# Earlier extra blocks, early gathers of two result planes with a rare-token fallback, and a new split of the final sum between TensorE and VectorE

A Trainium2 kernel in raw Bass, reviewed for correctness before it was run.

## The reference

~~~python
import numpy as np
import jax
import jax.numpy as jnp
def _softmax(x, axis=-1):
    return jax.nn.softmax(x, axis=axis)
def _gelu(x):
    return jax.nn.gelu(x, approximate=True)
def _silu(x):
    return jax.nn.silu(x)
def _sigmoid(x):
    return jax.nn.sigmoid(x)
def _layernorm(x, axis=-1, eps=1e-05):
    m = jnp.mean(x, axis=axis, keepdims=True)
    v = jnp.var(x, axis=axis, keepdims=True)
    return (x - m) / jnp.sqrt(v + eps)
def _scatter_add(tgt, idx, src, axis=0):
    return tgt.at[idx].add(src)
def _segment_sum(src, seg, n):
    return jax.ops.segment_sum(src, seg, n)
kernel_name = 'mk_sandwich_d1_jaxref_r8_67650f'
def setup_inputs(seed: int=0):
    np.random.seed(seed)
    _w = jnp.asarray
    def _L0_attn_setup():
        import jax, jax.numpy as jnp
        import numpy as np
        B, T, C = (4, 512, 256)
        key = jax.random.key(seed)
        k0, k1, k2, k3 = jax.random.split(key, 4)
        s = 0.02
        x = jax.random.normal(k0, (B, T, C), jnp.float32)
        W_act = jax.random.normal(k1, (C, 2 * C), jnp.float32) * s
        W_val = jax.random.normal(k2, (C, C), jnp.float32) * s
        W_rec = jax.random.normal(k3, (C, 2 * C), jnp.float32) * s
        return {'x': x, 'W_act': W_act, 'W_val': W_val, 'W_rec': W_rec}
    _L0_attn_in = _L0_attn_setup()
    def _L0_ffn_setup():
        import jax, jax.numpy as jnp
        import numpy as np
        B, S, H = (2, 64, 256)
        E, I, K = (64, 176, 6)
        NS = 2
        SH_I = I * NS
        key = jax.random.key(seed)
        ks = jax.random.split(key, 6)
        s = 0.02
        return {'hidden_states': jax.random.normal(ks[0], (B, S, H), jnp.float32), 'gate_w': jax.random.normal(ks[1], (E, H), jnp.float32) * s, 'experts_w1': jax.random.normal(ks[2], (E, I, H), jnp.float32) * s, 'experts_w2': jax.random.normal(ks[3], (E, H, I), jnp.float32) * s, 'shared_gate_up': jax.random.normal(ks[4], (2 * SH_I, H), jnp.float32) * s, 'shared_down': jax.random.normal(ks[5], (H, SH_I), jnp.float32) * s}
    _L0_ffn_in = _L0_ffn_setup()
    _d = {'L0_attn_x': _L0_attn_in['x'], 'L0_attn_W_act': _L0_attn_in['W_act'], 'L0_attn_W_val': _L0_attn_in['W_val'], 'L0_attn_W_rec': _L0_attn_in['W_rec'], 'L0_ffn_gate_w': _L0_ffn_in['gate_w'], 'L0_ffn_experts_w1': _L0_ffn_in['experts_w1'], 'L0_ffn_experts_w2': _L0_ffn_in['experts_w2'], 'L0_ffn_shared_gate_up': _L0_ffn_in['shared_gate_up'], 'L0_ffn_shared_down': _L0_ffn_in['shared_down']}
    _x0 = _d['L0_attn_x']
    _d['L0_attn_x'] = jax.random.normal(jax.random.fold_in(jax.random.key(seed), 1), (2, 512, 256), dtype=_x0.dtype)
    del _x0
    return _d
def reference(L0_attn_x, L0_attn_W_act, L0_attn_W_val, L0_attn_W_rec, L0_ffn_gate_w, L0_ffn_experts_w1, L0_ffn_experts_w2, L0_ffn_shared_gate_up, L0_ffn_shared_down):
    def _L0_attn_ref(x, W_act, W_val, W_rec):
        import jax, jax.numpy as jnp
        import numpy as np
        B, T, C = (4, 512, 256)
        Bx, Tx, Cx = x.shape
        shifted = jnp.concatenate([jnp.zeros_like(x[:, :1]), x[:, :-1]], axis=1)
        ct = jnp.concatenate([shifted, x], axis=-1)
        xv = jax.nn.sigmoid(jax.nn.relu(jnp.einsum('btk,ck->btc', ct, W_act)))
        z = xv.reshape(Bx, Tx, Cx // 2, 2)
        re, im = (z[..., 0], z[..., 1])
        mag = jnp.sqrt(re * re + im * im)
        m = jax.lax.cummax(mag, axis=1)
        re, im = (re / m, im / m)
        def cmul(a, b):
            ar, ai = a
            br, bi = b
            return (ar * br - ai * bi, ar * bi + ai * br)
        re_p, im_p = jax.lax.associative_scan(cmul, (re, im), axis=1)
        kv = jnp.stack([re_p, im_p], axis=-1).reshape(Bx, Tx, Cx)
        r = jax.nn.sigmoid(jax.nn.relu(jnp.einsum('btk,ck->btc', ct, W_rec)))
        return jnp.einsum('btk,ck->btc', kv, W_val) * r ** 4
    def _L0_ffn_ref(hidden_states, gate_w, experts_w1, experts_w2, shared_gate_up, shared_down):
        import jax, jax.numpy as jnp
        import numpy as np
        B, S, H = (2, 64, 256)
        E, I, K = (64, 176, 6)
        NS = 2
        SH_I = I * NS
        orig_shape = hidden_states.shape
        x = hidden_states.reshape(-1, orig_shape[-1])
        router_logits = x @ gate_w.T
        probs = jax.nn.softmax(router_logits, axis=-1)
        topk_w, topk_idx = jax.lax.top_k(probs, K)
        topk_w = topk_w / jnp.sum(topk_w, axis=-1, keepdims=True)
        combine = jnp.sum(jax.nn.one_hot(topk_idx, E, dtype=x.dtype) * topk_w[..., None], axis=1)
        h = jax.nn.silu(jnp.einsum('th,eih->tei', x, experts_w1))
        y = jnp.einsum('tei,ehi->teh', h, experts_w2)
        routed_out = jnp.einsum('teh,te->th', y, combine)
        gu = x @ shared_gate_up.T
        g, u = jnp.split(gu, 2, axis=-1)
        shared_out = jax.nn.silu(g) * u @ shared_down.T
        return (routed_out + shared_out).reshape(orig_shape)
    x = L0_attn_x
    x = x + _layernorm(_L0_attn_ref(_layernorm(x, axis=-1), L0_attn_W_act, L0_attn_W_val, L0_attn_W_rec), axis=-1)
    x = x + _layernorm(_L0_ffn_ref(_layernorm(x, axis=-1), L0_ffn_gate_w, L0_ffn_experts_w1, L0_ffn_experts_w2, L0_ffn_shared_gate_up, L0_ffn_shared_down), axis=-1)
    return x
_drawn_inputs = setup_inputs
def setup_inputs(seed=0):
    import zlib
    import numpy as np
    out = dict(_drawn_inputs(seed))
    spreads = {}
    factors = {}
    for name, (base, spread) in spreads.items():
        noise = np.random.default_rng([zlib.crc32(name.encode()), seed]).standard_normal(out[name].shape)
        drawn = base * np.exp(spread * noise) if base else spread * noise
        out[name] = jnp.asarray(drawn.astype(out[name].dtype))
    for name, factor in factors.items():
        out[name] = (out[name] * factor).astype(out[name].dtype)
    return out
~~~

## The kernel before

This version passed the check below.

Parts that the change does not touch are left out, as marked.

~~~python
from contextlib import ExitStack
import concourse.bass as bass
from concourse import mybir
F32 = mybir.dt.float32
BF16 = mybir.dt.bfloat16
I32 = mybir.dt.int32
U32 = mybir.dt.uint32
U16 = mybir.dt.uint16
ALU = mybir.AluOpType
ACT = mybir.ActivationFunctionType
AX = mybir.AxisListType
P = 128
EPS = 1e-5
TOPK = 6
EXTRA = 2
RING = 8
SPAN = 1024
def moe_block(nc, x, w_act, w_rec, w_val, gate, pairs, w12, w2b, sgu, sd_a, sd_b, out):
    NTOK, C = x.shape
    NT = NTOK // P
    B = 2
    T = NTOK // B
    TB = T // P
    KC = C // P
    E = gate.shape[2]
    I = (w12.shape[2] - C) // KC
    IR = I - P
    HALF = 64
    PK = 2 * P + HALF + IR
    PW2 = KC * PK
    PW = pairs.shape[2]
    IS = sgu.shape[2] // 2
    SC = [(0, P), (P, P), (2 * P, IS - 2 * P)]
    NB = E + EXTRA
    NP = NB // 2
    X0 = E - 8
    W = C + E // 2
    YTRASH = TOPK * NTOK
    assert EXTRA == 2 and X0 % 2 == 0
    assert NT == 8 and KC == 2 and B == 2 and E % 2 == 0 and 0 < IR <= HALF and len(SC) == 3
    assert NTOK <= SPAN and PW == PW2 + 3 * C
    x_slots = nc.dram_tensor("x_slots", [E * SPAN + 2 * EXTRA * P, W], F32).ap()
    y_rows = nc.dram_tensor("y_rows", [YTRASH + (8 + EXTRA) * P, C], F32).ap()
    with ExitStack() as ctx:
        def sb(name, shape, dt=F32):
            return ctx.enter_context(nc.sbuf_tensor(name, shape, dt))
        def sem(name):
            return ctx.enter_context(nc.semaphore(name))
        bank = [ctx.enter_context(nc.psum_tensor(f"bank{i}", [P, 512], F32)) for i in range(8)]
# ... lines 50 to 64 left out
        sda_sb = sb("sda_sb", [P, 2, C])
        sdb_sb = sb("sdb_sb", [SC[2][1], C])
        x_sb = sb("x_sb", [P, NT, C])
        work = sb("work", [P, NT, C])
        work2 = sb("work2", [P, NT, C])
        early = sb("early", [P, 8 * W])
        xnT = early[:, 0:KC * B * (T + 1)].rearrange("p (k b t) -> p k b t", k=KC, b=B)
        xg = early[:].rearrange("p (n w) -> p n w", n=8)
        zbuf = sb("zbuf", [P, 2 * B * T])
        Z = zbuf[:].rearrange("p (m b t) -> p m b t", m=2, b=B)
        yS = zbuf[:].rearrange("p (n d) -> p n d", n=8)
        rows = sb("rows", [P, NT, W])
        w_all = sb("w_all", [P, 2 * RING, PW])
        w_flat = w_all[:].rearrange("p j w -> p (j w)")
        LOW = TOPK // 2
        ya = [w_flat[:, NT * C * n:NT * C * (n + 1)].rearrange("p (c d) -> p c d", c=NT) for n in range(TOPK)]
        yb = w_flat[:, 0:2 * NT * C].rearrange("p (k c d) -> p k c d", k=2, c=NT)
        def scan_part(n, k):
            at = RING * PW + B * T * n
            return w_flat[:, at:at + B * T].rearrange("p (k t) -> p k t", k=k)
        hidT = sb("hidT", [P, 3, NTOK])
        hid_flat = hidT[:].rearrange("p a t -> p (a t)")
        diag = hidT[:].rearrange("p a t -> p (a t)").rearrange("p (c k t) -> p c k t", c=NT, k=LOW)
        empty_rows = hidT[:].rearrange("p a t -> p (a t)")[:, 0:8 * W].rearrange("p (n w) -> p n w", n=8)
        r4 = sb("r4", [P, NT, C])
        r4_flat = r4[:].rearrange("p c d -> p (c d)")
        prob, cw = (r4_flat[:, NT * E * n:NT * E * (n + 1)].rearrange("p (c e) -> p c e", c=NT) for n in range(2))
# ... lines 92 to 187 left out
        count_read = sem("count_read")
        slot_done = sem("slot_done")
        pos_done = sem("pos_done")
        init_done = sem("init_done")
        y_zero = sem("y_zero")
        sent_first = [[sem(f"sent_first{u}_{p}") for p in range(3)] for u in range(2)]
        sent = [[sem(f"sent{k}_{p}") for p in range(2)] for k in range(TOPK)]
        token_done = sem("token_done")
        ext_done = sem("ext_done")
        gu_ps = sem("gu_ps")
        gu_sil = sem("gu_sil")
        gu_mul = sem("gu_mul")
        dn_ps = sem("dn_ps")
        dn_cp = sem("dn_cp")
        xg_in = [sem(f"xg_in{j}") for j in range(8)]
        w_ld = [sem(f"w_ld{j}") for j in range(2 * RING)]
        w_ext = [sem(f"w_ext{n}") for n in range(EXTRA)]
        ext_fill = sem("ext_fill")
        xz_in = [sem(f"xz_in{n}") for n in range(EXTRA)]
# ... lines 207 to 224 left out
        o_y_ps = sem("o_y_ps")
        o_y = sem("o_y")
        def scattered(s):
            return 16 * (s // 8 + 1)
        UNIT = (range(0, TB), range(TB, TB + 2), range(TB + 2, NT))
        def is_extra(s):
            return X0 <= s < X0 + EXTRA
        def expert(s):
            return s if s < X0 else s - EXTRA
        def home(q):
            return q % (2 * RING)
        def loaded(q):
            return 16 * (1 + (q >= 2 * RING))
        QUADS = (2, 26)
        LATE = 4
        LOOP_AT = 7
        EXTRA_AT = 18
        in_loop = range(2 * RING, E // 2)
        assert LATE * PW >= 4 * B * T and 8 * W + T <= 3 * NTOK
        UP = (1, 2, 4, 8)
        assert T % (2 * UP[-1]) == 0
        def parts(scratch, n):
            return tuple(scratch[:, k, 0:2 * n].rearrange("p (m n) -> p m n", m=2) for k in range(2))
        def factors(b, first, end, dist, scratch):
            n = (end - 1 - first) // (2 * dist) + 1
            return (Z[:, :, b, first:end:2 * dist], Z[:, :, b, first - dist:end - dist:2 * dist],
                    parts(scratch, n))
        CUT = 13 * T // 16
        def in_work(c):
            return work[:, c, :]
        def in_x(c):
            return x_sb[:, c, :]
        def in_sum(c):
            return sum_b[c // 2][:, C * (c % 2):C * (c % 2) + C]
        def in_row(c):
# ... lines 260 to 262 left out
        def _(sp):
# ... lines 264 to 282 left out
            def load_rows(s):
                sp.dma_start(xg[:, s % 8, :], x_slots[SPAN * s:SPAN * s + P, :]).then_inc(xg_in[s % 8], 16)
            for q in (*range(RING), *range(RING + LATE, 2 * RING)):
                load_pair(q)
# ... lines 287 to 289 left out
            for p in range(3):
                sp.wait_ge(sent_first[0][p], 16 * TOPK * TB // 3)
                sp.wait_ge(sent_first[1][p], 16 * TOPK * 2 // 3)
            for s in range(8):
                if s < TOPK:
                    for p in range(2):
                        sp.wait_ge(sent[TOPK - 1 - s][p], 16)
                load_rows(s)
            def extra_rows(n):
# ... lines 299 to 305 left out
                to_k = wx[:, 0:PW2].rearrange("p (k i) -> p k i", k=KC)
                sp.dma_start(to_k[:, :, P * n:P * n + P], by_k[:, :, 0:P]).then_inc(w_ext[n], 16)
                sp.dma_start(to_k[:, :, 2 * P + HALF * n:2 * P + HALF * n + IR], by_k[:, :, P:I]).then_inc(w_ext[n], 16)
            def extra_second(n, e):
                one = w12[bass.ds(e, 1)].rearrange("e p n -> p (e n)")
                sp.dma_start(wx[:, PW2 + C * n:PW2 + C * n + C], one[:, KC * I:KC * I + C]).then_inc(w_ext[n], 16)
                sp.dma_start(wx[HALF * n:HALF * n + IR, PW2 + 2 * C:PW],
                             w2b[bass.ds(e, 1)].rearrange("e p n -> p (e n)")).then_inc(w_ext[n], 16)
            for s in range(E - 8):
                sp.wait_ge(token_done, s // 2 + 1)
                load_rows(s + 8)
                for n in range(EXTRA):
                    if s == EXTRA_AT + 8 * n:
                        extra_rows(n)
                    elif s == EXTRA_AT + 8 * n + 2:
                        e = extra_expert(n)
                        extra_first(n, e)
                    elif s == EXTRA_AT + 8 * n + 4:
                        extra_second(n, e)
                n = (s - LOOP_AT) // 3
                if s >= LOOP_AT and (s - LOOP_AT) % 3 == 0 and n < len(in_loop):
                    q = in_loop[n]
                    sp.wait_ge(y_ps, q - 2 * RING + 1)
                    load_pair(q)
            with sp.If(sp.value_load(ext_i[0:1, 2 * EXTRA:2 * EXTRA + 1], min_val=0, max_val=1)):
                sp.wait_ge(y_ps, NP)
                for s in range(NB - 8, NB):
                    sp.wait_ge(scat[s % 8], scattered(s))
                for k in range(TOPK):
                    sp.dma_start(yr[:, k], zeros[:].unsqueeze(1).to_broadcast([P, NT, C])).then_inc(y_zero, 16)
                sp.wait_ge(y_zero, 16 * TOPK)
                with sp.Fori(0, E) as e:
                    sp.wait_ge(o_y, e * NT + 1)
                    sp.dma_start(ow12, w12[bass.ds(e, 1)].rearrange("e p n -> p (e n)")).then_inc(o_ld, 16)
                    sp.dma_start(ow2b, w2b[bass.ds(e, 1)].rearrange("e p n -> p (e n)")).then_inc(o_ld, 16)
            for s in range(NB - TOPK - 8, NB - TOPK):
                sp.wait_ge(scat[s % 8], scattered(s))
            for k in range(TOPK)[::-1]:
                s = NB - 1 - k
                sp.wait_ge(scat[s % 8], scattered(s))
                if k >= 2:
                    sp.dma_start(ya[k], yr[:, k]).then_inc(ya_in[k], 16)
            for p in range(4):
                sp.dma_start(yb[:, :, 2 * p:2 * p + 2, :], yr[:, 0:2, 2 * p:2 * p + 2, :]).then_inc(yb_in[p], 16)
            outv = out.rearrange("(c p) d -> p c d", p=P)
            for k in range(4):
                sp.wait_ge(fin_dve, k + 1)
                sp.dma_start(outv[:, 2 * k:2 * k + 2, :], work[:, 2 * k:2 * k + 2, :]).then_inc(out_done, 16)
            sp.wait_ge(out_done, 64)
        @block.gpsimd
        def _(pool):
            pool.memset(ident[:], 0.0).then_inc(consts, 1)
            pool.wait_ge(consts, 1)
            pool.affine_select(out=ident[:], in_=ident[:], compare_op=ALU.not_equal, fill=1.0, base=0,
                               pattern=[[-1, P]], channel_multiplier=1).then_inc(consts, 1)
            pool.memset(half_one[:, 0:1], 0.5).then_inc(consts, 1)
            pool.memset(half_one[:, 1:2], 1.0).then_inc(consts, 1)
            pool.memset(zeros[:], 0.0).then_inc(consts, 1)
            pool.memset(ones[:], 1.0).then_inc(consts, 1)
            pool.wait_ge(consts, 6)
            pool.affine_select(out=tri[:], in_=ones[:], compare_op=ALU.is_gt, fill=0.0, base=0,
                               pattern=[[1, P]], channel_multiplier=-1).then_inc(consts, 1)
            pool.memset(xnT[:, :, :, 0:1], 0.0).then_inc(consts, 1)
            pool.iota(row_no[:], [[0, 1]], base=0, channel_multiplier=1,
                      allow_small_or_imprecise_dtypes=True).then_inc(consts, 1)
            pool.memset(empty_rows, 0.0).then_inc(consts, 1)
            pool.wait_ge(consts, 10)
            pool.iota(empty_rows[:, :, C:W].bitcast(U16), [[P, 8], [0, E]], base=YTRASH, channel_multiplier=1
                      ).then_inc(consts, 1)
            pool.iota(spare_no[:], [[P, EXTRA]], base=E * SPAN, channel_multiplier=0,
                      allow_small_or_imprecise_dtypes=True).then_inc(consts, 1)
            pool.iota(turn_no[:, 0:TB], [[TOPK * NTOK + 1, TB]], base=TOPK * NTOK, channel_multiplier=NT,
                      allow_small_or_imprecise_dtypes=True).then_inc(consts, 1)
            pool.iota(turn_no[:, TB:NT], [[2, 2], [TOPK * NTOK + 1, 2]], base=TOPK * NTOK + TB, channel_multiplier=NT,
                      allow_small_or_imprecise_dtypes=True).then_inc(consts, 1)
            pool.memset(below[:, :, E:E + 2], 2e38).then_inc(consts, 1)
            pool.iota(expert8[:], [[0, TB], [SPAN // P, E]], base=0, channel_multiplier=0,
                      allow_small_or_imprecise_dtypes=True).then_inc(consts, 1)
            pool.iota(ext_no[:], [[1, EXTRA], [0, E]], base=0, channel_multiplier=0,
                      allow_small_or_imprecise_dtypes=True).then_inc(consts, 1)
            pool.iota(ext_e[:], [[0, EXTRA], [1, E]], base=0, channel_multiplier=0,
                      allow_small_or_imprecise_dtypes=True).then_inc(consts, 1)
            steps = [0]
            def mark(ins):
                steps[0] += 1
                ins.then_inc(pool_chain, 1)
            def link(ins):
                mark(ins)
                pool.wait_ge(pool_chain, steps[0])
            def scale(b, t0):
                m, v = mag2[b][:, t0:], inv[b][:, t0:]
                pool.wait_ge(inv_act, b + 1)
# ... lines 398 to 403 left out
                link(pool.tensor_tensor(Z[:, :, b, t0:], Z[:, :, b, t0:],
                                        inv[b][:, t0:].unsqueeze(1).to_broadcast([P, 2, T - t0]), ALU.mult))
            def level(b, first, dist):
                hi, lo, (pr, pi) = factors(b, first, T, dist, prod_pool)
                n = hi.shape[2]
# ... lines 409 to 418 left out
            def send(u):
                pool.wait_ge(slot_done, u + 1)
                wide = len(UNIT[u])
                for n in range(TOPK * wide):
# ... lines 423 to 425 left out
                    if n >= 3 and u == 2:
                        pool.wait_ge(sent[TOPK - 1 - (n - 3) // 2][(n - 3) % 2], 16)
                    pool.indirect_dma_start(x_slots, bass.IndirectOffsetOnAxis(
                        ap=slot_i[:, c, k:k + 1], axis=0), rows[:, c, :], None
                        ).then_inc(sent_first[u][n % 3] if u < 2 else sent[k][n % 2], 16)
            pool.wait_ge(init_done, 16 * (E // 8 + 1))
            send(0)
            send(1)
            send(2)
            for s in range(NB):
                if s == 4:
# ... lines 437 to 442 left out
                    for n in range(EXTRA):
                        pool.indirect_dma_start(x_slots, bass.IndirectOffsetOnAxis(
                            ap=ext_r[:, n:n + 1], axis=0), xz[:, n, :], None).then_inc(ext_fill, 16)
                pool.wait_ge(y_done, s + 1)
                pool.wait_ge(token_done, s // 2 + 1)
# ... lines 448 to 450 left out
        def _(act):
# ... lines 452 to 454 left out
            def normalise(q, dst, src, c0, first=2, n=TB):
                act.wait_ge(rstd_done, q + 1)
                act.wait_ge(shift_done, q + 1)
                for c in range(c0 + first, c0 + n):
                    act.activation(dst(c), src(c), ACT.Identity, bias=shift[:, c:c + 1],
                                   scale=rstd[:, c:c + 1]).then_inc(norm_act, 1)
            def gate_z(b):
                for m in range(2):
                    n = 2 * b + m
                    act.wait_ge(z_ps, n + 1)
                    act.activation(Z[:, m, b, :], bank[4 + n][:], ACT.Tanh, scale=0.5).then_inc(z_th, 1)
                    act.wait_ge(z_th, n + 1)
                    act.activation(Z[:, m, b, :], Z[:, m, b, :], ACT.Relu).then_inc(z_relu, 1)
# ... lines 468 to 472 left out
            def gate_r(k):
                rk = r4[:, 2 * k:2 * k + 2, :]
                act.wait_ge(r_ps, k + 1)
                act.activation(rk, bank[k][:].rearrange("p (c d) -> p c d", c=2), ACT.Tanh, scale=0.5).then_inc(r_th, 1)
                act.wait_ge(r_th, k + 1)
                act.activation(rk, rk, ACT.Relu).then_inc(r_relu, 1)
                act.wait_ge(r_relu, k + 1)
                act.activation(rk, rk, ACT.Square, scale=0.5, bias=half_one[:, 0:1]).then_inc(r_sq, 1)
                act.wait_ge(r_sq, k + 1)
                act.activation(rk, rk, ACT.Square).then_inc(r4_done, 1)
            def gate_silu(n):
                rows = SC[n % 3][1]
                act.wait_ge(gu_ps, n + 1)
                if n >= 2:
                    act.wait_ge(gu_mul, n - 1)
                act.activation(gsil[0:rows, n % 2, :], bank[2 * (n % 2)][0:rows, :], ACT.Silu).then_inc(gu_sil, 1)
            def copy_down(k):
                act.wait_ge(dn_ps, k + 1)
                act.activation(work[:, 2 * k:2 * k + 2, :], dn_b[k][:].rearrange("p (c d) -> p c d", c=2),
                               ACT.Copy).then_inc(dn_cp, 1)
            def turned(u):
                first, n, w = UNIT[u][0], len(UNIT[u]), P * (UNIT[u][0] % TB)
# ... lines 495 to 500 left out
            for k in range(KC):
                act.wait_ge(xnT_ps, k + 1)
                act.activation(xnT[:, k, 0, 1:T + 1], bank[k][:], ACT.Copy).then_inc(xnT_act, 1)
            normalise(1, in_work, in_x, TB)
            act.wait_ge(consts, 4)
            gate_z(0)
            first_inv(0)
            act.wait_ge(xnT_ps, 4)
            act.activation(xnT[:, 1, 1, 1:T + 1], bank[3][:], ACT.Copy).then_inc(xnT_act, 1)
            gate_z(1)
            gate_r(0)
# ... lines 512 to 541 left out
            for t in range(NP):
# ... lines 543 to 545 left out
                    act.wait_ge(y_ps, t - 3)
                else:
                    act.wait_ge(consts, 18)
                act.activation(hT[:, u, :], h[:, 0:2 * P], ACT.Silu).then_inc(h_done, 1)
                act.activation(hT_r[0:HALF + IR, u, :], h[0:HALF + IR, 2 * P:3 * P], ACT.Silu).then_inc(h_done, 1)
                for s in (2 * t, 2 * t + 1):
                    if E // 2 <= s < E // 2 + LOW * NT:
                        c, k = divmod(s - E // 2, LOW)
                        act.wait_ge(wk_done, 1)
                        act.activation(diag[:, c, k, :], ident[:], ACT.Copy, scale=wk[:, c, k:k + 1]).then_inc(diag_done, 1)
            act.wait_ge(ext_done, 1)
            with act.If(act.value_load(ext_i[0:1, 2 * EXTRA:2 * EXTRA + 1], min_val=0, max_val=1)):
                act.wait_ge(y_ps, NP)
                with act.Fori(0, E * NT) as n:
                    act.wait_ge(o_h_ps, n + 1)
                    act.activation(hT[:, 0, 0:P], h_b[0][:, 0:P], ACT.Silu).then_inc(o_h, 1)
                    act.activation(hT_r[0:IR, 0, :], h_b[0][0:IR, P:2 * P], ACT.Silu).then_inc(o_h, 1)
            for p in range(4):
                first_rsqrt(8 + p, 2 * p, 2)
                normalise(8 + p, in_work, in_sum if p else in_work, 2 * p, first=0, n=2)
        @block.tensor
        def _(pe):
            WARM = 30
# ... lines 569 to 628 left out
            def rank(u):
                a, z = UNIT[u][0], UNIT[u][-1] + 1
                pe.wait_ge(mask_done, u + 1)
                pe.matmul(rank_b[:, E * a:E * z], tri[:], mask[:, a:z, :].rearrange("p c e -> p (c e)"),
                          start=True, stop=False)
                for t in range(1, z):
                    c0 = max(a, t)
                    pe.matmul(rank_b[:, E * c0:E * z], ones[:], mask[:, c0 - t:z - t, :].rearrange("p c e -> p (c e)"),
                              start=False, stop=False)
                pe.matmul(rank_b[:, E * a:E * z], ones[:], expert8[:, 0:z - a, :].rearrange("p c e -> p (c e)"),
                          start=False, stop=True).then_inc(rank_ps, 1)
            def counts():
                for t in range(NT):
                    mm = pe.matmul(count_b[:, 0:E], ones[:], mask[:, t, :], start=(t == 0), stop=(t == NT - 1))
                mm.then_inc(count_ps, 1)
            KEEP = 10
            def keep_warm(b, n):
                for _ in range(n):
                    pe.matmul(b[:], ident[:], attw[:, 0:2 * C], start=True, stop=True)
            pe.wait_ge(consts, 8)
            for _ in range(WARM):
                pe.transpose(bank[7][:, 0:P], ident[:], ident[:])
            pe.wait_ge(norm_dve, 2)
            pe.wait_ge(norm_act, 2)
            for mm in turn(0, in_work, bank[0:2]):
# ... lines 654 to 769 left out
            def turn_rows(t):
                if t >= 2:
                    pe.wait_ge(xT_done, t - 1)
                for i in range(2):
                    s = 2 * t + i
                    if is_extra(s):
                        pe.wait_ge(xz_in[s - X0], 16)
                    else:
                        pe.wait_ge(xg_in[expert(s) % 8], 16 * (expert(s) // 8 + 1))
# ... lines 779 to 783 left out
            pe.wait_ge(rank_read, 3)
            pe.wait_ge(count_read, 1)
            pe.wait_ge(dn_cp, 4)
            turn_rows(0)
# ... lines 788 to 807 left out
                    turn_rows(t + 1)
                main(t)
                rest(t)
                if t == QUADS[1]:
                    output(t - 2, t - 1)
                else:
                    output(t - 1)
            output(NP - 1)
            def add_rows(k, c, rows):
                return pe.matmul(in_sum(c), diag[:, c, k, :], rows, start=(k == 2 and c % 2 == 0),
                                 stop=(k == 0 and c == 1))
            pe.wait_ge(h_done, 2 * NP)
            for _ in range(KEEP):
                pe.matmul(h_b[0][:], ident[:], x2nT[:, 0, 0:T], start=True, stop=True)
            pe.wait_ge(ext_done, 1)
            with pe.If(pe.value_load(ext_i[0:1, 2 * EXTRA:2 * EXTRA + 1], min_val=0, max_val=1)):
                with pe.Fori(0, E) as e:
                    pe.wait_ge(o_ld, 32 * e + 32)
                    for c in range(NT):
                        for k in range(KC):
                            pe.matmul(h_b[0][:, 0:P], ow12[:, I * k:I * k + P], x2nT[:, k, P * c:P * c + P],
                                      start=(k == 0), stop=(k == KC - 1))
                        for k in range(KC):
                            mm = pe.matmul(h_b[0][0:IR, P:2 * P], ow12[:, I * k + P:I * k + I],
                                           x2nT[:, k, P * c:P * c + P], start=(k == 0), stop=(k == KC - 1))
                        mm.then_inc(o_h_ps, 1)
                        pe.wait_ge(o_h, 2 * NT * e + 2 * c + 2)
                        pe.wait_ge(o_y, NT * e + c + 1)
                        pe.matmul(y_b[0][:, 0:C], hT[:, 0, 0:P], ow12[:, KC * I:KC * I + C], start=True, stop=False)
                        pe.matmul(y_b[0][:, 0:C], hT_r[0:IR, 0, :], ow2b, start=False, stop=True).then_inc(o_y_ps, 1)
            pe.wait_ge(diag_done, LOW * NT)
            pe.wait_ge(xT_done, NP)
            pe.wait_ge(y_done, NB)
            pe.wait_ge(ya_in[LOW], 16)
            for _ in range(KEEP // 2):
                pe.matmul(h_b[0][:], ident[:], x2nT[:, 0, 0:T], start=True, stop=True)
            pe.wait_ge(ya_in[2], 16)
            for c in range(NT):
                add_rows(2, c, ya[2][:, c, :])
            for p in range(4):
                pe.wait_ge(yb_in[p], 16)
                for c in (2 * p, 2 * p + 1):
                    for k in (1, 0):
                        mm = add_rows(k, c, yb[:, k, c, :])
                if p:
                    pe.wait_ge(high_done, 1)
                    pe.matmul(in_sum(2 * p), ident[:], work[:, 2 * p, :], start=False, stop=False)
                    mm = pe.matmul(in_sum(2 * p + 1), ident[:], work[:, 2 * p + 1, :], start=False, stop=True)
                mm.then_inc(sum_ps, 1)
        @block.vector
        def _(dve):
            count = [0]
            def mark(ins):
                count[0] += 1
                ins.then_inc(d, 1)
            def settle():
                dve.wait_ge(d, count[0])
            def link(ins):
# ... lines 866 to 873 left out
            def variances(c0, n=TB):
                settle()
                cs = slice(c0, c0 + n)
                dve.tensor_scalar(ve[:, cs], mv[:, cs, 1], EPS, None, ALU.add).then_inc(var_done, 1)
            def sharpen(q, c0, n=TB):
                cs = slice(c0, c0 + n)
# ... lines 880 to 903 left out
            def multiply(hi, lo, room):
# ... lines 905 to 909 left out
                link(dve.tensor_tensor(hi[:, 1], pr[:, 1], pi[:, 1], ALU.add))
            def level(b, first, end, dist):
                multiply(*factors(b, first, end, dist, prod[b]))
            def scan_blocks(b):
# ... lines 914 to 919 left out
            def gate_up(n):
                half, rows = n // 3, SC[n % 3][1]
                dve.wait_ge(gu_sil, n + 1)
                dve.tensor_tensor(hidT[0:rows, n % 3, T * half:T * half + T], gsil[0:rows, n % 2, :],
                                  bank[2 * (n % 2) + 1][0:rows, :], ALU.mult).then_inc(gu_mul, 1)
            def residual(b):
                c0 = TB * b
# ... lines 927 to 961 left out
            def choose(h):
# ... lines 963 to 973 left out
                settle()
                dve.tensor_scalar(mask[:, at, :], left[:, at, 0:E], 2.5e38, None, ALU.is_gt).then_inc(mask_done, 1)
                dve.wait_ge(mask_done, h + 1)
                link(dve.tensor_tensor_scan(prob[:, at, :].rearrange("p c e -> p (c e)"),
# ... lines 978 to 985 left out
                dve.wait_ge(mask_done, h + 1)
                dve.scalar_tensor_tensor(key[:, at, :], rk[:, at, :], 1.0, mask[:, at, :], ALU.add, ALU.mult
                                         ).then_inc(rank_read, 1)
                dve.wait_ge(rank_read, h + 1)
                for c in cs:
                    mark(dve.max(topk[:, c, :], key[:, c, :]))
                settle()
                dve.tensor_scalar(slot_i[:, at, 0:TOPK], topk[:, at, 0:TOPK], -1.0, None, ALU.add
                                  ).then_inc(slot_done, 1)
            def weigh(n):
                every = [P, NT, E]
                k = (n - 4) // 3
                if n == 0:
                    dve.wait_ge(lg_exp, 1)
                    link(dve.tensor_tensor(cw, prob, mask[:], ALU.mult))
                elif n == 1:
                    link(dve.tensor_reduce(wsum[:], cw, AX.X, ALU.add))
                elif n == 2:
                    link(dve.reciprocal(wnorm[:], wsum[:]))
# ... lines 1005 to 1010 left out
                elif k < TOPK - 1:
                    link(dve.tensor_reduce(wk[:, :, k], prob, AX.X, ALU.add))
                else:
                    dve.tensor_reduce(wk[:, :, k], prob, AX.X, ALU.add).then_inc(wk_done, 1)
            shape = [P, EXTRA, E]
            before_b, upto_b = before[:].unsqueeze(1).to_broadcast(shape), upto[:].unsqueeze(1).to_broadcast(shape)
            count_all = total[:].unsqueeze(1).to_broadcast(shape)
            def count_blocks():
                dve.wait_ge(count_ps, 1)
                dve.tensor_copy(total[:], count_b[:, 0:E]).then_inc(count_read, 1)
                dve.wait_ge(count_read, 1)
                link(dve.tensor_scalar(full_i[:], total[:], float(P - 1), None, ALU.add))
                link(dve.tensor_scalar(full_i[:], full_i[:], 7, None, ALU.arith_shift_right))
                link(dve.tensor_scalar(full[:], full_i[:], -1.0, 0.0, ALU.add, ALU.max))
                link(dve.tensor_tensor_scan(upto[:], full[:], zeros[:, 0:E], 0.0, ALU.add, ALU.add))
                link(dve.tensor_tensor(before[:], upto[:], full[:], ALU.subtract))
            def find_extra():
                mark(dve.tensor_tensor(ext_a, before_b, ext_no[:], ALU.is_le))
                mark(dve.tensor_tensor(ext_b, upto_b, ext_no[:], ALU.is_gt))
                link(dve.scalar_tensor_tensor(ext_m, ext_no[:], 1.0, before_b, ALU.add, ALU.subtract))
                link(dve.tensor_tensor(ext_a, ext_a, ext_b, ALU.mult))
                link(dve.tensor_tensor(ext_b, ext_a, ext_e[:], ALU.mult))
                link(dve.tensor_reduce(ext_s[:, 0, :], ext_b, AX.X, ALU.add))
                mark(dve.tensor_tensor(ext_h, ext_e[:], ext_s[:, 0, :].unsqueeze(2).to_broadcast(shape), ALU.is_equal))
                link(dve.scalar_tensor_tensor(ext_b, ext_e[:], float(SPAN // P), ext_m, ALU.mult, ALU.add))
                link(dve.scalar_tensor_tensor(ext_b, ext_b, -float(E * SPAN // P), ext_no[:], ALU.add, ALU.subtract))
# ... lines 1037 to 1041 left out
                mark(dve.tensor_copy(ext_i[:, 0:EXTRA], ext_s[:, 0, :]))
                link(dve.scalar_tensor_tensor(ext_s[:, 1, :], ext_s[:, 1, :], float(P), spare_no[:], ALU.mult, ALU.add))
                mark(dve.tensor_copy(ext_i[:, EXTRA:2 * EXTRA], ext_s[:, 1, :]))
                link(dve.tensor_scalar(ext_v[:], ext_s[:, 2, :], row_no[:, 0:1], None, ALU.is_le))
                link(dve.scalar_tensor_tensor(ext_s[:, 1, :], ext_s[:, 1, :], -float(EXTRA * P), spare_no[:],
                                              ALU.add, ALU.subtract))
                link(dve.tensor_tensor(ext_s[:, 1, :], ext_s[:, 1, :], ext_v[:], ALU.mult))
                link(dve.tensor_scalar(ext_s[:, 1, :], ext_s[:, 1, :], row_no[:, 0:1], float(EXTRA * P), ALU.add, ALU.add))
                link(dve.tensor_tensor(ext_r[:], ext_s[:, 1, :], spare_no[:], ALU.add))
                link(dve.tensor_scalar(ext_i[:, 2 * EXTRA:], upto[:, E - 1:E], float(EXTRA), None, ALU.is_gt))
                dve.tensor_copy(nt0[:, 0:1], ext_s[:, 0, 0:1]).then_inc(ext_done, 1)
            dve.wait_ge(z_sq, 2)
            dve.tensor_tensor(mag2[0], sq[:, 0, 0, :], sq[:, 1, 0, :], ALU.add).then_inc(mag_done, 1)
            running_max(0)
            dve.tensor_scalar(Z[:, :, 0, CUT:], Z[:, :, 0, CUT:], 1.0, None, ALU.add).then_inc(z_plus, 1)
            dve.wait_ge(inv_act, 1)
            dve.wait_ge(pk, 1)
            m, v = mag2[0][:, 0:CUT], inv[0][:, 0:CUT]
            link(dve.scalar_tensor_tensor(m, v, -0.5, v, ALU.mult, ALU.mult))
# ... lines 1061 to 1115 left out
            variances(6, 2)
            sharpen(7, 6, 2)
            normalise(7, in_row, in_x, 6, 1)
            choose(1)
            columns(2)
            place(1)
            choose(2)
            gate_up(1)
            place(2)
            gate_up(2)
            dve.tensor_tensor(prob, below[:, :, 0:E], top8[:, :, 2:3].to_broadcast([P, NT, E]), ALU.subtract
                              ).then_inc(lg_sub, 1)
            gate_up(3)
            dve.wait_ge(consts, 18)
            count_blocks()
            find_extra()
            gate_up(4)
            gate_up(5)
            def take_rows(t):
# ... lines 1135 to 1139 left out
                if is_extra(s):
                    link(dve.tensor_tensor(ext_h, ext_h, xz[:, :, C:W].bitcast(U16), ALU.mult))
                    link(dve.tensor_reduce(ext_s[:, 2, :], ext_h, AX.X, ALU.add))
                    dve.tensor_copy(token_i[:, s % 32:s % 32 + 2], ext_s[:, 2, :]).then_inc(token_done, 1)
                else:
                    at = 2 * (W * (expert(s) % 8) + C) + expert(s)
                    dve.tensor_copy(token_i[:, s % 32:s % 32 + 2], early[:].bitcast(U16)[:, at:at + 2 * W + 2:2 * W + 1]
                                    ).then_inc(token_done, 1)
            def take_output(t):
                dve.wait_ge(y_ps, t + 1)
                for s in (2 * t, 2 * t + 1):
                    if s >= 8:
                        dve.wait_ge(scat[s % 8], scattered(s - 8))
                    dve.tensor_copy(yS[:, s % 8, :], y_b[s % 4][:, 0:C]).then_inc(y_done, 1)
            take_rows(0)
# ... lines 1155 to 1168 left out
            for t in range(QUADS[1], NP):
                if t > QUADS[1] and t + 1 < NP:
                    take_rows(t + 1)
                if t == QUADS[1]:
                    take_output(t - 2)
                take_output(t - 1)
            take_output(NP - 1)
            with dve.If(dve.value_load(ext_i[0:1, 2 * EXTRA:2 * EXTRA + 1], min_val=0, max_val=1)):
                dve.wait_ge(dn_cp, 4)
                dve.tensor_copy(nt0[:, 0:1], nt0[:, 0:1]).then_inc(o_y, 1)
                with dve.Fori(0, E) as e:
                    dve.wait_ge(o_y, e * NT + 1)
                    for c in range(NT):
                        dve.wait_ge(o_y_ps, e * NT + c + 1)
                        dve.scalar_tensor_tensor(work[:, c, :], y_b[0][:, 0:C], cw[:, c, bass.ds(e, 1)],
                                                 work[:, c, :], ALU.mult, ALU.add).then_inc(o_y, 1)
                dve.wait_ge(o_y, E * NT + 1)
            def final_add(p):
                cs = slice(2 * p, 2 * p + 2)
                dve.wait_ge(norm_act, 14 + 2 * p)
                dve.tensor_tensor(work[:, cs, :], work[:, cs, :], x_sb[:, cs, :], ALU.add).then_inc(fin_dve, 1)
            dve.wait_ge(dn_cp, 4)
            dve.wait_ge(wk_done, 1)
            for k in range(LOW, TOPK)[::-1]:
                dve.wait_ge(ya_in[k], 16)
                for c in range(NT):
                    mark(dve.scalar_tensor_tensor(work[:, c, :], ya[k][:, c, :], wk[:, c, k:k + 1], work[:, c, :],
                                                  ALU.mult, ALU.add))
                settle()
            dve.tensor_copy(nt0[:, 0:1], nt0[:, 0:1]).then_inc(high_done, 1)
            for p in range(4):
                dve.wait_ge(sum_ps, p + 1)
                if p == 0:
# ... lines 1202 to 1209 left out
def kernel(L0_attn_x, L0_attn_W_act, L0_attn_W_val, L0_attn_W_rec, L0_ffn_gate_w, L0_ffn_experts_w1,
# ... lines 1211 to 1216 left out
    KC = C // P
    E, I, _ = L0_ffn_experts_w1.shape
    IS = L0_ffn_shared_down.shape[1]
# ... lines 1220 to 1227 left out
    IR, HALF = I - P, 64
# ... lines 1229 to 1249 left out
    aps = {n: nc.dram_tensor(n, a.shape, F32, kind="ExternalInput").ap() for n, a in arrays.items()}
    out = nc.dram_tensor("out", (bx * tx, C), F32, kind="ExternalOutput").ap()
# ... lines 1252 to 1255 left out
~~~

## The change

The change shortens the tail of the mixture-of-experts block. Each token's six results are ordered by expert number, so planes 5 and 4 are nearly always complete well before the last expert. They are now read back at positions 55 and 59 instead of positions 60 and 61. A count of the rare tokens that break this assumption joins the overflow test and sends such inputs to the dense fallback, which clears the two planes read early. The extra blocks move forward to positions 44 and 45, and TensorE now sums planes 4, 1 and 0 while VectorE sums 5, 3 and 2.

~~~diff
--- before.py
+++ after.py
@@ -32,9 +32,9 @@
     IS = sgu.shape[2] // 2
     SC = [(0, P), (P, P), (2 * P, IS - 2 * P)]
     NB = E + EXTRA
     NP = NB // 2
-    X0 = E - 8
+    X0 = E - 20
     W = C + E // 2
     YTRASH = TOPK * NTOK
     assert EXTRA == 2 and X0 % 2 == 0
     assert NT == 8 and KC == 2 and B == 2 and E % 2 == 0 and 0 < IR <= HALF and len(SC) == 3
@@ -70,16 +70,19 @@
         early = sb("early", [P, 8 * W])
         xnT = early[:, 0:KC * B * (T + 1)].rearrange("p (k b t) -> p k b t", k=KC, b=B)
         xg = early[:].rearrange("p (n w) -> p n w", n=8)
         zbuf = sb("zbuf", [P, 2 * B * T])
+        rare = sb("rare", [P, 2, NT], BF16)
+        rare_no = sb("rare_no", [P, 1])
         Z = zbuf[:].rearrange("p (m b t) -> p m b t", m=2, b=B)
         yS = zbuf[:].rearrange("p (n d) -> p n d", n=8)
         rows = sb("rows", [P, NT, W])
         w_all = sb("w_all", [P, 2 * RING, PW])
         w_flat = w_all[:].rearrange("p j w -> p (j w)")
         LOW = TOPK // 2
         ya = [w_flat[:, NT * C * n:NT * C * (n + 1)].rearrange("p (c d) -> p c d", c=NT) for n in range(TOPK)]
         yb = w_flat[:, 0:2 * NT * C].rearrange("p (k c d) -> p k c d", k=2, c=NT)
+        BY_PE = (4, 1, 0)
         def scan_part(n, k):
             at = RING * PW + B * T * n
             return w_flat[:, at:at + B * T].rearrange("p (k t) -> p k t", k=k)
         hidT = sb("hidT", [P, 3, NTOK])
@@ -193,8 +196,9 @@
         sent_first = [[sem(f"sent_first{u}_{p}") for p in range(3)] for u in range(2)]
         sent = [[sem(f"sent{k}_{p}") for p in range(2)] for k in range(TOPK)]
         token_done = sem("token_done")
         ext_done = sem("ext_done")
+        rare_done = sem("rare_done")
         gu_ps = sem("gu_ps")
         gu_sil = sem("gu_sil")
         gu_mul = sem("gu_mul")
         dn_ps = sem("dn_ps")
@@ -230,8 +234,13 @@
         def is_extra(s):
             return X0 <= s < X0 + EXTRA
         def expert(s):
             return s if s < X0 else s - EXTRA
+        def position(e):
+            return e if e < X0 else e + EXTRA
+        EARLY = (E - 11, E - 7)
+        def complete(k):
+            return position(EARLY[TOPK - 1 - k] if k >= 4 else E - 1 - k)
         def home(q):
             return q % (2 * RING)
         def loaded(q):
             return 16 * (1 + (q >= 2 * RING))
@@ -311,9 +320,9 @@
                 sp.dma_start(wx[:, PW2 + C * n:PW2 + C * n + C], one[:, KC * I:KC * I + C]).then_inc(w_ext[n], 16)
                 sp.dma_start(wx[HALF * n:HALF * n + IR, PW2 + 2 * C:PW],
                              w2b[bass.ds(e, 1)].rearrange("e p n -> p (e n)")).then_inc(w_ext[n], 16)
             for s in range(E - 8):
-                sp.wait_ge(token_done, s // 2 + 1)
+                sp.wait_ge(token_done, position(s) // 2 + 1)
                 load_rows(s + 8)
                 for n in range(EXTRA):
                     if s == EXTRA_AT + 8 * n:
                         extra_rows(n)
@@ -326,8 +335,15 @@
                 if s >= LOOP_AT and (s - LOOP_AT) % 3 == 0 and n < len(in_loop):
                     q = in_loop[n]
                     sp.wait_ge(y_ps, q - 2 * RING + 1)
                     load_pair(q)
+            def landed(first, last):
+                for s in range(first, last + 1):
+                    sp.wait_ge(scat[s % 8], scattered(s))
+            landed(complete(5) - 7, complete(5))
+            sp.dma_start(ya[5], yr[:, 5]).then_inc(ya_in[5], 16)
+            landed(complete(5) + 1, complete(4))
+            sp.dma_start(ya[4], yr[:, 4]).then_inc(ya_in[4], 16)
             with sp.If(sp.value_load(ext_i[0:1, 2 * EXTRA:2 * EXTRA + 1], min_val=0, max_val=1)):
                 sp.wait_ge(y_ps, NP)
                 for s in range(NB - 8, NB):
                     sp.wait_ge(scat[s % 8], scattered(s))
@@ -337,15 +353,12 @@
                 with sp.Fori(0, E) as e:
                     sp.wait_ge(o_y, e * NT + 1)
                     sp.dma_start(ow12, w12[bass.ds(e, 1)].rearrange("e p n -> p (e n)")).then_inc(o_ld, 16)
                     sp.dma_start(ow2b, w2b[bass.ds(e, 1)].rearrange("e p n -> p (e n)")).then_inc(o_ld, 16)
-            for s in range(NB - TOPK - 8, NB - TOPK):
-                sp.wait_ge(scat[s % 8], scattered(s))
-            for k in range(TOPK)[::-1]:
-                s = NB - 1 - k
-                sp.wait_ge(scat[s % 8], scattered(s))
-                if k >= 2:
-                    sp.dma_start(ya[k], yr[:, k]).then_inc(ya_in[k], 16)
+            landed(complete(4) + 1, complete(3))
+            sp.dma_start(ya[3], yr[:, 3]).then_inc(ya_in[3], 16)
+            landed(complete(3) + 1, NB - 1)
+            sp.dma_start(ya[2], yr[:, 2]).then_inc(ya_in[2], 16)
             for p in range(4):
                 sp.dma_start(yb[:, :, 2 * p:2 * p + 2, :], yr[:, 0:2, 2 * p:2 * p + 2, :]).then_inc(yb_in[p], 16)
             outv = out.rearrange("(c p) d -> p c d", p=P)
             for k in range(4):
@@ -551,9 +564,10 @@
                 for s in (2 * t, 2 * t + 1):
                     if E // 2 <= s < E // 2 + LOW * NT:
                         c, k = divmod(s - E // 2, LOW)
                         act.wait_ge(wk_done, 1)
-                        act.activation(diag[:, c, k, :], ident[:], ACT.Copy, scale=wk[:, c, k:k + 1]).then_inc(diag_done, 1)
+                        act.activation(diag[:, c, k, :], ident[:], ACT.Copy, scale=wk[:, c, BY_PE[k]:BY_PE[k] + 1]
+                                       ).then_inc(diag_done, 1)
             act.wait_ge(ext_done, 1)
             with act.If(act.value_load(ext_i[0:1, 2 * EXTRA:2 * EXTRA + 1], min_val=0, max_val=1)):
                 act.wait_ge(y_ps, NP)
                 with act.Fori(0, E * NT) as n:
@@ -637,12 +651,13 @@
                               start=False, stop=False)
                 pe.matmul(rank_b[:, E * a:E * z], ones[:], expert8[:, 0:z - a, :].rearrange("p c e -> p (c e)"),
                           start=False, stop=True).then_inc(rank_ps, 1)
             def counts():
+                pe.wait_ge(rare_done, 1)
+                pe.matmul(count_b[:, E:E + 2 * NT], ones[:], rare[:].rearrange("p k c -> p (k c)"), start=True, stop=True)
                 for t in range(NT):
                     mm = pe.matmul(count_b[:, 0:E], ones[:], mask[:, t, :], start=(t == 0), stop=(t == NT - 1))
                 mm.then_inc(count_ps, 1)
-            KEEP = 10
             def keep_warm(b, n):
                 for _ in range(n):
                     pe.matmul(b[:], ident[:], attw[:, 0:2 * C], start=True, stop=True)
             pe.wait_ge(consts, 8)
@@ -813,13 +828,14 @@
                 else:
                     output(t - 1)
             output(NP - 1)
             def add_rows(k, c, rows):
-                return pe.matmul(in_sum(c), diag[:, c, k, :], rows, start=(k == 2 and c % 2 == 0),
+                return pe.matmul(in_sum(c), diag[:, c, BY_PE.index(k), :], rows, start=(k == BY_PE[0] and c % 2 == 0),
                                  stop=(k == 0 and c == 1))
+            def keep_busy(n):
+                for _ in range(n):
+                    pe.matmul(h_b[0][:], ident[:], x2nT[:, 0, 0:T], start=True, stop=True)
             pe.wait_ge(h_done, 2 * NP)
-            for _ in range(KEEP):
-                pe.matmul(h_b[0][:], ident[:], x2nT[:, 0, 0:T], start=True, stop=True)
             pe.wait_ge(ext_done, 1)
             with pe.If(pe.value_load(ext_i[0:1, 2 * EXTRA:2 * EXTRA + 1], min_val=0, max_val=1)):
                 with pe.Fori(0, E) as e:
                     pe.wait_ge(o_ld, 32 * e + 32)
@@ -837,14 +853,15 @@
                         pe.matmul(y_b[0][:, 0:C], hT_r[0:IR, 0, :], ow2b, start=False, stop=True).then_inc(o_y_ps, 1)
             pe.wait_ge(diag_done, LOW * NT)
             pe.wait_ge(xT_done, NP)
             pe.wait_ge(y_done, NB)
-            pe.wait_ge(ya_in[LOW], 16)
-            for _ in range(KEEP // 2):
-                pe.matmul(h_b[0][:], ident[:], x2nT[:, 0, 0:T], start=True, stop=True)
+            pe.wait_ge(ya_in[4], 16)
+            for c in range(NT):
+                add_rows(4, c, ya[4][:, c, :])
+            keep_busy(5)
+            pe.wait_ge(ya_in[3], 16)
+            keep_busy(3)
             pe.wait_ge(ya_in[2], 16)
-            for c in range(NT):
-                add_rows(2, c, ya[2][:, c, :])
             for p in range(4):
                 pe.wait_ge(yb_in[p], 16)
                 for c in (2 * p, 2 * p + 1):
                     for k in (1, 0):
@@ -991,8 +1008,13 @@
                     mark(dve.max(topk[:, c, :], key[:, c, :]))
                 settle()
                 dve.tensor_scalar(slot_i[:, at, 0:TOPK], topk[:, at, 0:TOPK], -1.0, None, ALU.add
                                   ).then_inc(slot_done, 1)
+            def find_rare():
+                mark(dve.tensor_scalar(rare[:, 0, :], topk[:, :, 5], float(SPAN * (EARLY[0] + 1)), None, ALU.is_gt))
+                settle()
+                dve.tensor_scalar(rare[:, 1, :], topk[:, :, 4], float(SPAN * (EARLY[1] + 1)), None, ALU.is_gt
+                                  ).then_inc(rare_done, 1)
             def weigh(n):
                 every = [P, NT, E]
                 k = (n - 4) // 3
                 if n == 0:
@@ -1016,15 +1038,17 @@
             before_b, upto_b = before[:].unsqueeze(1).to_broadcast(shape), upto[:].unsqueeze(1).to_broadcast(shape)
             count_all = total[:].unsqueeze(1).to_broadcast(shape)
             def count_blocks():
                 dve.wait_ge(count_ps, 1)
-                dve.tensor_copy(total[:], count_b[:, 0:E]).then_inc(count_read, 1)
-                dve.wait_ge(count_read, 1)
+                link(dve.tensor_copy(total[:], count_b[:, 0:E]))
                 link(dve.tensor_scalar(full_i[:], total[:], float(P - 1), None, ALU.add))
                 link(dve.tensor_scalar(full_i[:], full_i[:], 7, None, ALU.arith_shift_right))
                 link(dve.tensor_scalar(full[:], full_i[:], -1.0, 0.0, ALU.add, ALU.max))
                 link(dve.tensor_tensor_scan(upto[:], full[:], zeros[:, 0:E], 0.0, ALU.add, ALU.add))
                 link(dve.tensor_tensor(before[:], upto[:], full[:], ALU.subtract))
+                link(dve.tensor_reduce(rare_no[:], count_b[:, E:E + 2 * NT], AX.X, ALU.add))
+                dve.scalar_tensor_tensor(rare_no[:], rare_no[:], float(EXTRA + 1), upto[:, E - 1:E], ALU.mult, ALU.add
+                                         ).then_inc(count_read, 1)
             def find_extra():
                 mark(dve.tensor_tensor(ext_a, before_b, ext_no[:], ALU.is_le))
                 mark(dve.tensor_tensor(ext_b, upto_b, ext_no[:], ALU.is_gt))
                 link(dve.scalar_tensor_tensor(ext_m, ext_no[:], 1.0, before_b, ALU.add, ALU.subtract))
@@ -1047,9 +1071,10 @@
                                               ALU.add, ALU.subtract))
                 link(dve.tensor_tensor(ext_s[:, 1, :], ext_s[:, 1, :], ext_v[:], ALU.mult))
                 link(dve.tensor_scalar(ext_s[:, 1, :], ext_s[:, 1, :], row_no[:, 0:1], float(EXTRA * P), ALU.add, ALU.add))
                 link(dve.tensor_tensor(ext_r[:], ext_s[:, 1, :], spare_no[:], ALU.add))
-                link(dve.tensor_scalar(ext_i[:, 2 * EXTRA:], upto[:, E - 1:E], float(EXTRA), None, ALU.is_gt))
+                dve.wait_ge(count_read, 1)
+                link(dve.tensor_scalar(ext_i[:, 2 * EXTRA:], rare_no[:], float(EXTRA), None, ALU.is_gt))
                 dve.tensor_copy(nt0[:, 0:1], ext_s[:, 0, 0:1]).then_inc(ext_done, 1)
             dve.wait_ge(z_sq, 2)
             dve.tensor_tensor(mag2[0], sq[:, 0, 0, :], sq[:, 1, 0, :], ALU.add).then_inc(mag_done, 1)
             running_max(0)
@@ -1121,8 +1146,9 @@
             place(1)
             choose(2)
             gate_up(1)
             place(2)
+            find_rare()
             gate_up(2)
             dve.tensor_tensor(prob, below[:, :, 0:E], top8[:, :, 2:3].to_broadcast([P, NT, E]), ALU.subtract
                               ).then_inc(lg_sub, 1)
             gate_up(3)
@@ -1174,8 +1200,12 @@
                 take_output(t - 1)
             take_output(NP - 1)
             with dve.If(dve.value_load(ext_i[0:1, 2 * EXTRA:2 * EXTRA + 1], min_val=0, max_val=1)):
                 dve.wait_ge(dn_cp, 4)
+                for k in (5, 4):
+                    dve.wait_ge(ya_in[k], 16)
+                    mark(dve.tensor_copy(ya[k], zeros[:].unsqueeze(1).to_broadcast([P, NT, C])))
+                settle()
                 dve.tensor_copy(nt0[:, 0:1], nt0[:, 0:1]).then_inc(o_y, 1)
                 with dve.Fori(0, E) as e:
                     dve.wait_ge(o_y, e * NT + 1)
                     for c in range(NT):
@@ -1188,9 +1218,9 @@
                 dve.wait_ge(norm_act, 14 + 2 * p)
                 dve.tensor_tensor(work[:, cs, :], work[:, cs, :], x_sb[:, cs, :], ALU.add).then_inc(fin_dve, 1)
             dve.wait_ge(dn_cp, 4)
             dve.wait_ge(wk_done, 1)
-            for k in range(LOW, TOPK)[::-1]:
+            for k in (5, 3, 2):
                 dve.wait_ge(ya_in[k], 16)
                 for c in range(NT):
                     mark(dve.scalar_tensor_tensor(work[:, c, :], ya[k][:, c, :], wk[:, c, k:k + 1], work[:, c, :],
                                                   ALU.mult, ALU.add))
~~~

## The check

The check is the build for the chip, then a run in the instruction-level simulator with its race detector on. The run must end, and the outputs must be finite and agree with the reference within bounds. The ways it can end:

A. it passes
B. a data race: two accesses to the same memory (SBUF, PSUM or DRAM) that nothing orders, a PSUM bank conflict among them
C. a semaphore race: a wait that different increments can meet, or an increment or clear that is not ordered with a wait and can change what the wait sees
D. deadlock or hang: instructions wait on each other for ever, whether the build finds the cycle, the simulator stops, or the run times out
E. NaN or inf turns up in an output or on the way
F. wrong values: finite, but they differ from the reference by more than the check allows
G. a read of memory that was never written or still holds another tile's data, or an access out of bounds
H. the build refuses the kernel: no space, an operand or instruction that the hardware rules do not allow, or a check of the builder such as low-precision accumulation
I. the chip stops the program with an error

## The review, before the run

**Early reads of y_rows.** `complete(5)` is position(53) = 55 and `complete(4)` is position(57) = 59. `landed(48, 55)` waits for all eight `scat` semaphores, and `landed(56, 59)` follows. No later scatter can fill these counts early, because `take_output` waits for `scattered(s - 8)` before it refills a `yS` slot. Scatters 56 to 65 still run, but they touch plane 5 only for a rare token. The old code also read planes while later scatters were in flight.

**Rare test.** The key is 1024·e + rank + 1. Expert 53 reaches at most 55296, which is not above `SPAN * (EARLY[0] + 1)`; expert 54 starts at 55297. The bound for plane 4 is right in the same way.

**w_all reuse.** `ya[4]` and `ya[5]` cover columns 8192 to 12288, which are slots 5 to 8. Their last pairs are q = 21 to 24, used at t = 21, 23, 24 and 25. Position 55 landing implies `y_ps` ≥ 28, so those weights are dead.

**Row ring.** `position(s) // 2 + 1` accounts for the extra pair now at t = 22. At s = 44 it asks for 24, which is `take_rows(23)`, the pair holding experts 44 and 45. The extra weights are issued by s = 30, well before t = 22. That pair now falls inside the `QUADS` range, whose body is not shown.

**count_b.** The rare matmul writes columns 64:80. The counting group's `start=True` then clears the bank's written-bits but not its data, as the Trainium skill's PSUM page states. Both reads come before `count_read`, which TensorE awaits before reusing banks.

**rare_done.** VectorE runs `gate_up(1)`, `place(2)`, then `find_rare()`. TensorE must issue its second gate/up group before `counts()`, or the two engines block each other. That order is in omitted lines, but it is the natural one.

**PE sum.** `BY_PE = (4, 1, 0)` is used consistently for `diag`, `start` and the indexing. Planes 5, 3 and 2 go to VectorE, so all six are covered once.

**The `d` count across the VectorE branch deserves the least trust.** `mark` does two things: `count[0] += 1` while the program is being built, and `ins.then_inc(d, 1)` when the instruction runs. `settle` waits for `d` to reach `count[0]`. The change puts this inside `with dve.If(...)`:

`mark(dve.tensor_copy(ya[k], zeros[:].unsqueeze(1).to_broadcast([P, NT, C])))`

It is built for k = 5 and k = 4, so the Python count always rises by 2. The semaphore rises by 2 only if the branch runs. The old body avoided this by raising only the fallback's own semaphore, `o_y`.

Let N be the count before the branch. After it, the k = 5 pass of `for k in (5, 3, 2)` marks eight instructions, and `settle()` waits for N + 2 + 8. With the branch skipped, `d` stops at N + 8. VectorE alone advances `d`, and it is the engine waiting.

`high_done` is then never raised, so TensorE stops at `pe.wait_ge(high_done, 1)` for p = 1. `fin_dve` never rises either, so the sync engine cannot store the output.

The branch is normally skipped. It needs more than two overflow blocks or one rare token. Six of 64 experts all at or above 54 has odds of about 210 in 75 million per token, roughly 0.3 % over 1024 tokens. Mean load is 96 rows per expert against 128, so two extra blocks normally suffice. If the branch were taken, the counts would balance.

**Other.** `KEEP` is removed; an omitted use would break the build, but the visible uses are all replaced. `rare` is BF16 and is multiplied by `ones`, presumably the same type as `mask`.

Chances: A 5 %, B 3 %, C 2 %, D 84 %, E 0.5 %, F 1.5 %, G 1 %, H 2.5 %, I 0.5 %.

Forecast: D

## The result

The version deadlocked.

~~~text
DeadlockException: Deadlock detected!
simulate(): machine quiescent with 41 timeline(s) still parked — deadlock:
  core 0 I-1380: parked on SemWait { wait: SyncWait { sync_type: semaphore, id: 113, ant_name: Some("var_done"), wait_mode: sem_ge_imm, wait_value: Some(9), wait_reg: None }, receive_overhead_ns: 8 }
  core 0 I-1382: parked on DeviceAcquire { device: Engine { engine: Activation, component: WAIT_STAGE }, role: OTHER, parts: DeviceParts { mask: 65535, mode: 0 } }
  core 0 I-2637: parked on DeviceAcquire { device: Engine { engine: PE, component: WAIT_STAGE }, role: OTHER, parts: DeviceParts { mask: 65535, mode: 0 } }
  core 0 I-2637: parked on SemWait { wait: SyncWait { sync_type: semaphore, id: 236, ant_name: Some("high_done"), wait_mode: sem_ge_imm, wait_value: Some(1), wait_reg: None }, receive_overhead_ns: 29 }
  core 0 I-2638: parked on DeviceAcquire { device: Engine { engine: PE, component: WAIT_STAGE }, role: OTHER, parts: DeviceParts { mask: 65535, mode: 0 } }
  core 0 I-2640: parked on DeviceAcquire { device: Engine { engine: PE, component: WAIT_STAGE }, role: OTHER, parts: DeviceParts { mask: 65535, mode: 0 } }
  core 0 I-2641: parked on DeviceAcquire { device: Engine { engine: PE, component: WAIT_STAGE }, role: OTHER, parts: DeviceParts { mask: 65535, mode: 0 } }
  core 0 I-2642: parked on DeviceAcquire { device: Engine { engine: PE, component: WAIT_STAGE }, role: OTHER, parts: DeviceParts { mask: 65535, mode: 0 } }
  core 0 I-2643: parked on DeviceAcquire { device: Engine { engine: PE, component: WAIT_STAGE }, role: OTHER, parts: DeviceParts { mask: 65535, mode: 0 } }
  core 0 I-2645: parked on DeviceAcquire { device: Engine { engine: PE, component: WAIT_STAGE }, role: OTHER, parts: DeviceParts { mask: 65535, mode: 0 } }
  core 0 I-2646: parked on DeviceAcquire { device: Engine { engine: PE, component: WAIT_STAGE }, role: OTHER, parts: DeviceParts { mask: 65535, mode: 0 } }
  core 0 I-2648: parked on DeviceAcquire { device: Engine { engine: PE, component: ISSUE_QUEUE }, role: OTHER, parts: DeviceParts { mask: 65535, mode: 0 } }
  core 0 I-3649: parked on SemWait { wait: SyncWait { sync_type: semaphore, id: 112, ant_name: Some("d"), wait_mode: sem_ge_imm, wait_value: Some(276), wait_reg: None }, receive_overhead_ns: 11 }
  core 0 I-3758: parked on SemWait { wait: SyncWait { sync_type: semaphore, id: 96, ant_name: Some("barrier_Pool_Activation_PE_DVE_SP_gather"), wait_mode: sem_ge_imm, wait_value: Some(4), wait_reg: None }, receive_overhead_ns: 8 }
[cut]
~~~

## The repair

A later version passed the same check. Against the failing version:

~~~diff
--- before.py
+++ after.py
@@ -1195,23 +1195,22 @@
             for t in range(QUADS[1], NP):
                 if t > QUADS[1] and t + 1 < NP:
                     take_rows(t + 1)
                 if t == QUADS[1]:
                     take_output(t - 2)
                 take_output(t - 1)
             take_output(NP - 1)
             with dve.If(dve.value_load(ext_i[0:1, 2 * EXTRA:2 * EXTRA + 1], min_val=0, max_val=1)):
                 dve.wait_ge(dn_cp, 4)
-                for k in (5, 4):
-                    dve.wait_ge(ya_in[k], 16)
-                    mark(dve.tensor_copy(ya[k], zeros[:].unsqueeze(1).to_broadcast([P, NT, C])))
-                settle()
-                dve.tensor_copy(nt0[:, 0:1], nt0[:, 0:1]).then_inc(o_y, 1)
+                dve.wait_ge(ya_in[5], 16)
+                dve.wait_ge(ya_in[4], 16)
+                dve.tensor_copy(w_flat[:, 4 * NT * C:6 * NT * C].rearrange("p (c d) -> p c d", d=C),
+                                zeros[:].unsqueeze(1).to_broadcast([P, 2 * NT, C])).then_inc(o_y, 1)
                 with dve.Fori(0, E) as e:
                     dve.wait_ge(o_y, e * NT + 1)
                     for c in range(NT):
                         dve.wait_ge(o_y_ps, e * NT + c + 1)
                         dve.scalar_tensor_tensor(work[:, c, :], y_b[0][:, 0:C], cw[:, c, bass.ds(e, 1)],
                                                  work[:, c, :], ALU.mult, ALU.add).then_inc(o_y, 1)
                 dve.wait_ge(o_y, E * NT + 1)
             def final_add(p):
                 cs = slice(2 * p, 2 * p + 2)
~~~

## Why

**The fault.** `mark` acts at two times. Its `count[0] += 1` runs while the program is built. Its `ins.then_inc(d, 1)` acts only if the instruction executes. `settle` waits for `d` to reach the build-time count.

The change puts two marked instructions inside VectorE's `with dve.If(...)`:

`mark(dve.tensor_copy(ya[k], zeros[:].unsqueeze(1).to_broadcast([P, NT, C])))`

Both arms of the run share one Python count, which always rises by 2 here. The semaphore rises by 2 only when the branch is taken. The body of the earlier version used no `mark`, `link` or `settle`, so its count was the same either way.

**The arithmetic.** Call the count before the branch N. With the branch skipped, `d` stays at N while the Python count is N + 2. The first pass of `for k in (5, 3, 2)` marks `NT` = 8 additions, and its `settle()` waits for N + 10. VectorE alone raises `d`, which stops at N + 8. The parked wait, `ant_name: Some("d")` with `wait_value: Some(276)`, fits N = 266. N cannot be counted independently, because many of the marked lines are left out.

**Where each engine stands, in code order.**
- VectorE, the holder, is at a `settle()` in front of the instruction that raises `high_done`. Its later waits on `sum_ps` are not reached.
- TensorE has passed its own `If` and `pe.wait_ge(y_done, NB)`. It waits at `pe.wait_ge(high_done, 1)`, first met at p = 1.
- ScalarE is parked on `var_done` ≥ 9. This fits `first_rsqrt(8 + p, 2 * p, 2)` at p = 0, though that function's body is left out.

So TensorE and, by that reading, ScalarE wait for VectorE, and VectorE waits for increments that no instruction will make. This is not a ring of engines.

**Was the branch taken?** The log places the wait. TensorE passed `y_done`, so VectorE had finished `take_output(NP - 1)`. `high_done` was not raised. Only the branch's `settle` and the three in the k loop lie between. Had the branch been taken, both copies would have run, the counts would have agreed, and none of these waits could stick. It was therefore skipped.

**The repair.** It removes the `mark` and the `settle()` from the branch. One `tensor_copy` over `w_flat[:, 4 * NT * C:6 * NT * C]` clears `ya[4]` and `ya[5]`, which are adjacent, and raises `o_y` itself. Build-time count and semaphore now agree on both paths.

This is a cure. The ordering that `settle()` gave inside the branch is kept by `o_y`. VectorE waits for it at the head of its `Fori` and again at `dve.wait_ge(o_y, E * NT + 1)`. TensorE waits for it before each fallback result. The dropped `nt0` copy had served only to carry the first `o_y` increment, so the `o_y` totals do not change.

Both `ya_in` waits now come before the one copy; each plane is still cleared after its own load has landed. Merging the copies is not itself the cure; it lets one instruction carry the single increment that `o_y` needs.

**Not settled.** No run shown is known to take the fallback, so its results, the clearing of the two planes included, are not run as far as the evidence goes. The log is cut, so the sync engine's position is not shown.

## On a chip

It would hang a chip too on any input that skips the branch: VectorE would wait on a value of `d` that no instruction supplies, and the run would end in a timeout. This rests on the code, and on the Trainium skill's page "Debugging Trainium Hangs", which lists unsatisfiable semaphore waits among the causes of hangs.

## The review in hindsight

The review was right in letter and cause. The deciding step was to read `mark` as two actions at two times and then work the total through the skipped branch: "After it, the k = 5 pass of `for k in (5, 3, 2)` marks eight instructions, and `settle()` waits for N + 2 + 8." It also named `high_done` at p = 1, which is where the log shows TensorE parked.

One step was looser than it looked. That the branch is skipped rested on odds, and the figure for a rare token covered only plane 5. The plane 4 test, at least five of six experts at or above 58, covers 349 of about 75 million choices, 25 of which the plane 5 test already counts. The union is 534, or about 0.7 % over 1024 tokens instead of 0.3 %. The conclusion does not change.

## What to carry to other kernels

When a builder keeps a running count in Python and the wait values come from it, check every counted instruction placed inside a runtime `If` or `Fori`. The Python count moves once, at build time, whatever the machine executes. Work the totals for both the taken and the skipped path. For each instruction inside such a body, check whether a wait outside the branch counts on the semaphore it raises; in the repair that semaphore is `o_y`, whose waits, in the code shown, all stand inside bodies under the same flag.
